# A change to a kernel

A Trainium2 kernel in Tile. Each change is traced through the code before it is run; then its result is given, and at the end why.

## The inputs

The reference program's inputs, by name, type and shape:

~~~text
x: float32 [384, 1024]
src: int32 [6528]
dst: int32 [6528]
edge_type_5: int32 [6528]
L0_gnn_edge_type_weights: float32 [4]
L0_gnn_wq: float32 [1024, 1024]
L0_gnn_bq: float32 [1024]
L0_gnn_wk: float32 [1024, 1024]
L0_gnn_bk: float32 [1024]
L0_gnn_wv: float32 [1024, 1024]
L0_gnn_bv: float32 [1024]
L0_gnn_wiq: float32 [1024, 1024]
L0_gnn_biq: float32 [1024]
L0_gnn_wik: float32 [1024, 1024]
L0_gnn_bik: float32 [1024]
L0_gnn_wiv: float32 [1024, 1024]
L0_gnn_biv: float32 [1024]
L0_gnn_wo: float32 [1024, 1024]
L0_gnn_bo: float32 [1024]
~~~

## The kernel

This version passes the check below.

~~~python
import itertools
from contextlib import ExitStack
import concourse.bass as bass
import concourse.tile as tile
from concourse import mybir
from concourse.masks import make_identity
from concourse._compat import with_exitstack
F32 = mybir.dt.float32
F32R = mybir.dt.float32r
I32 = mybir.dt.int32
F16 = mybir.dt.float16
PSC = 32768.0
AF = mybir.ActivationFunctionType
OP = mybir.AluOpType
AX = mybir.AxisListType
N, D, NT, KT, NP = 384, 1024, 3, 8, 8
E = 6528
EC = E // 128
CELLS = N * N
EPS = 1e-5
@with_exitstack
def gnn_kernel(ctx: ExitStack, tc: tile.TileContext, x, edges, erows, etw, wq, wk, wv, wiq, wik, wiv, wo,
               bcol, bo, out):
    nc = tc.nc
    const = ctx.enter_context(tc.tile_pool(name="const", bufs=1))
    big = ctx.enter_context(tc.tile_pool(name="big", bufs=1))
    wpool = ctx.enter_context(tc.tile_pool(name="wpool", bufs=4))
    work = ctx.enter_context(tc.tile_pool(name="work", bufs=2))
    psum = ctx.enter_context(tc.tile_pool(name="psum", bufs=2, space=bass.MemoryType.PSUM))
    dram = ctx.enter_context(tc.tile_pool(name="dram", bufs=1, space=bass.MemoryType.DRAM))
    ctx.enter_context(tc.manual_schedule())
    EB = 6
    NTAB, RNG = 3, EC // 3
    JI = [0, 1, 3, 5, 8, 11, 14, RNG]
    WARM = (20, 6, 0)
    def bank(tag):
        return psum.tile([128, 512], F32, tag=tag, name=tag, bufs={"g": 3, "a": 1}.get(tag, 2))
    def gtile(tag):
        return big.tile([128, 2, KT, N], F32R, tag=tag, name=tag)
    chunks = [("v", m) for m in range(8)] + [("q", m) for m in range(8)]
    chunks += [("iv", k) for k in range(8)] + [("k", m) for m in range(8)]
    for p in range(8):
        chunks += [("iq", p), ("ik", p)]
    chunks += [("o", k) for k in range(8)]
    W = {"v": wv, "q": wq, "k": wk, "iq": wiq, "ik": wik, "iv": wiv, "o": wo}
    raw, whl = {}, {}
    NCH = len(chunks)
    def load(w):
        if w >= NCH:
            return
        n, m = chunks[w]
        raw[w] = wpool.tile([128, D], F32, tag="raw", name="raw", bufs=4)
        nc.sync.dma_start(raw[w], W[n][m])
    def split_hi(w, dst=None, dve=False):
        if w >= NCH:
            return
        if dst is None:
            t = wpool.tile([128, 2, D], F32R, tag="whl", name="whl", bufs=4)
            dst = (t[:, 0, :], t[:, 1, :])
        whl[w] = dst
        if dve:
            nc.vector.tensor_copy(dst[0], raw[w])
        else:
            nc.scalar.activation(dst[0], raw[w], AF.Copy)
    def split_lo(w, eng=None):
        if w < NCH:
            hi, lo = whl[w]
            (eng or nc.vector).tensor_tensor(lo, raw[w], hi.bitcast(F32), OP.subtract)
    def split(w, lo_eng=None, dst=None, hi_dve=False):
        split_hi(w, dst, hi_dve)
        split_lo(w, lo_eng)
    G3 = gtile("g3")
    xall = G3.bitcast(F32).rearrange("p a k n -> p (a k n)")
    xt = [xall[:, t * D:(t + 1) * D] for t in range(NT)]
    xn = [xall[:, (NT + t) * D:(NT + t + 1) * D] for t in range(NT)]
    ert = work.tile([128, N], F32, tag="e", name="er", bufs=EB)
    er = ert[:, :2 * EC].bitcast(I32)
    for t in range(NT):
        nc.sync.dma_start(xt[t], x[t * 128:(t + 1) * 128, :])
    nc.sync.dma_start(er, erows)
    load(0)
    ed = const.tile([128, 3 * EC], I32, name="ed")
    nc.sync.dma_start(ed, edges)
    load(1)
    bc = const.tile([128, 48], F32, name="bc")
    nc.sync.dma_start(bc, bcol)
    ew = const.tile([128, 4], F32, name="ew")
    nc.sync.dma_start(ew, etw.partition_broadcast(128))
    ident = const.tile([128, 128], F32, name="ident")
    make_identity(nc, ident)
    upper = const.tile([128, 128], F32, name="upper")
    epsc = const.tile([128, 1], F32, name="epsc")
    nc.vector.memset(epsc, EPS / 4)
    sq = const.tile([128, 1], F32, name="sq")
    nc.scalar.activation(sq, epsc, AF.Sqrt)
    key = const.tile([128, EC], F32, name="key")
    cnt = const.tile([128, EC], F32, name="cnt")
    val = const.tile([128, EC], F32, name="val")
    idx = const.tile([128, EC], I32, name="idx")
    w8 = const.tile([128, 12], F32, name="w8")
    tmpe = ed.bitcast(F32).rearrange("p (a c) -> p a c", a=3)
    dump = const.tile([128, 1], F32, name="dump")
    tabs = [dram.tile([CELLS + 128, 1], F32, name=f"tab{g}") for g in range(NTAB)]
    ma = const.tile([128, NT, N], F32, name="ma")
    krow = dram.tile([EC, 128], F32, name="krow")
    zero = work.tile([128, N], F32, tag="e", name="zero", bufs=EB)
    mbt = {}
    def mask_consts():
        nc.gpsimd.memset(upper, 1.0)
        nc.gpsimd.affine_select(upper, upper, pattern=[[1, 128]], compare_op=OP.is_gt, fill=0.0, base=0,
                                channel_multiplier=-1)
        nc.gpsimd.iota(dump.bitcast(I32), pattern=[[0, 1]], base=CELLS, channel_multiplier=1)
        nc.gpsimd.tensor_copy(w8[:, 8:9], dump.bitcast(I32))
        nc.gpsimd.memset(zero, 0.0)
    def mask_fill():
        nc.gpsimd.memset(ma, -3.0e38)
        for j in range(NT):
            nc.gpsimd.tensor_scalar(ma[:, j, j * 128:(j + 1) * 128], ident, 3.0e38, -3.0e38, op0=OP.mult, op1=OP.add)
    def table_clear(g):
        nc.sync.dma_start(tabs[g][:CELLS, :].rearrange("(j p m) o -> p j (m o)", p=128, m=N),
                          zero[:, None, :].to_broadcast([128, NT, N]))
    def mask_floats():
        nc.gpsimd.tensor_copy(ed.bitcast(F32), ed)
    def mask_keys():
        nc.gpsimd.tensor_scalar(tmpe[:, 0, :], tmpe[:, 0, :], float(N), None, op0=OP.mult)
        nc.gpsimd.tensor_tensor(key, tmpe[:, 0, :], tmpe[:, 1, :], OP.add)
    def softplus_a():
        nc.vector.tensor_scalar(w8[:, 0:4], ew, 0.0, None, op0=OP.max)
        nc.vector.scalar_tensor_tensor(w8[:, 4:8], ew, -1.0, ew, op0=OP.mult, op1=OP.min)
    def softplus_b():
        nc.scalar.activation(w8[:, 4:8], w8[:, 4:8], AF.Exp)
        nc.scalar.activation(w8[:, 4:8], w8[:, 4:8], AF.Ln, bias=1.0)
        nc.scalar.activation(sq, epsc, AF.Exp)
    def softplus_c():
        nc.vector.tensor_tensor(w8[:, 4:8], w8[:, 4:8], w8[:, 0:4], OP.add)
        nc.vector.tensor_scalar(w8[:, 4:8], w8[:, 4:8], 8.0, 1.0e-37, op0=OP.mult, op1=OP.max)
    def mask_values():
        t, ty = tmpe[:, 0, :], tmpe[:, 2, :]
        nc.gpsimd.tensor_scalar(val, ty, 0.0, w8[:, 7:8], op0=OP.is_equal, op1=OP.mult)
        for i in range(4):
            nc.gpsimd.tensor_scalar(t, ty, float(i + 1), w8[:, 4 + i:5 + i], op0=OP.is_equal, op1=OP.mult)
            nc.gpsimd.tensor_tensor(val, val, t, OP.add)
    krt = work.tile([128, N], F32, tag="e", name="kr", bufs=EB)
    kf = ert[:, :2 * EC]
    def key_rows():
        nc.gpsimd.tensor_copy(kf, er)
        nc.gpsimd.tensor_scalar(kf[:, :EC], kf[:, :EC], float(N), None, op0=OP.mult)
        nc.gpsimd.tensor_tensor(krt[:, :EC], kf[:, :EC], kf[:, EC:], OP.add)
        nc.sync.dma_start(krow.rearrange("c j -> (c j)").rearrange("(p e) -> p e", p=128), krt[:, :EC])
    rows = {}
    PA = 6
    sc_order = [r * RNG + j for j in range(RNG) for r in range(NTAB)]
    def parts(g):
        return [(r * RNG + g * PA, min(r * RNG + (g + 1) * PA, (r + 1) * RNG)) for r in range(NTAB)]
    krv = {}
    def key_load(g, s):
        if s == 0:
            t = work.tile([128, 2, NT, N], F32, tag="pt", name="rows")
            krv[g] = t.rearrange("p a k n -> p (a k n)")
        c0, c1 = parts(g)[s]
        dst = krv[g][:, s * PA * 128:(s * PA + c1 - c0) * 128]
        for c in range(c0, c1):
            rows[c] = krv[g][:, (s * PA + c - c0) * 128:(s * PA + c - c0 + 1) * 128]
        nc.sync.dma_start(dst, krow[c0:c1, :].rearrange("c j -> (c j)").partition_broadcast(128))
    def mask_base():
        for j in range(NT):
            d = work.tile([128, N], F32, tag="e", name="d", bufs=EB)
            nc.gpsimd.tensor_tensor(d[:, :128], ident, w8[:, 7:8].to_broadcast([128, 128]), OP.mult)
            blk = ma[:, j, j * 128:(j + 1) * 128]
            nc.gpsimd.tensor_tensor(blk, blk, d[:, :128], OP.add)
    def mask_detect(c):
        junk = work.tile([128, 128], mybir.dt.bfloat16, tag="junk", name="junk", bufs=2)
        nc.vector.scalar_tensor_tensor(junk, rows[c], key[:, c:c + 1], upper,
                                       op0=OP.is_equal, op1=OP.mult, accum_out=cnt[:, c:c + 1])
    def mask_index(j0, j1):
        k, n, i, t0 = (a.rearrange("p (r j) -> p r j", r=NTAB)[:, :, j0:j1] for a in (key, cnt, idx, tmpe[:, 0, :]))
        nc.vector.scalar_tensor_tensor(t0, n, 2.0 * CELLS, k, op0=OP.mult, op1=OP.add)
        nc.vector.tensor_scalar(i, t0, w8[:, 8:9], None, op0=OP.min)
    def mask_scatter(i):
        c = sc_order[i]
        nc.gpsimd.indirect_dma_start(out=tabs[c // RNG],
                                     out_offset=bass.IndirectOffsetOnAxis(ap=idx[:, c:c + 1], axis=0),
                                     in_=val[:, c:c + 1], in_offset=None)
    def mask_load(g):
        assert nsc[0] == EC
        if g % 2 == 0:
            mbt["t"] = work.tile([128, 2, NT, N], F32, tag="pt", name="mbs")
        mbt[g] = mbt["t"][:, g % 2, :, :]
        nc.gpsimd.dma_start(mbt[g], tabs[g][:CELLS, :].rearrange("(j p m) o -> p j (m o)", p=128, m=N))
    def mask_select(g):
        nc.vector.copy_predicated(ma, mbt[g].bitcast(I32), mbt[g])
    hT = gtile("g1")
    lnt = work.tile([128, N], F32, tag="e", name="lnt", bufs=EB)
    var, negm, root, vq, inv, rstd = (lnt[:, c:c + NT] for c in (4, 8, 12, 16, 20, 24))
    var = lnt[:, 1:2 * NT:2]
    rrow = work.tile([128, 2, N], F32R, tag="qs", name="rrow").bitcast(F32)[:, 0, :]
    def ln_bn(t, h):
        nc.vector.bn_stats(lnt[:, 30 + 12 * t + 6 * h:36 + 12 * t + 6 * h], xt[t][:, h * 512:(h + 1) * 512])
    def ln_mean(t):
        nc.vector.bn_aggr(lnt[:, 2 * t:2 * t + 2],
                          lnt[:, 30 + 12 * t:42 + 12 * t].rearrange("p (a b) -> p a b", a=2))
        if t < 2:
            nc.scalar.mul(negm[:, t:t + 1], lnt[:, 2 * t:2 * t + 1], -1.0)
    def ln_root():
        nc.scalar.activation(root, var, AF.Sqrt, bias=epsc, scale=0.25)
        nc.scalar.activation(vq, var, AF.Identity, bias=epsc, scale=0.25)
    def ln_rstd():
        nc.vector.reciprocal(inv, root)
        nc.vector.tensor_tensor(inv, inv, vq, OP.mult)
        nc.vector.tensor_tensor(root, root, inv, OP.add)
        nc.vector.reciprocal(rstd, root)
    def ln_row():
        ps = bank("t")
        for t in range(NT):
            nc.tensor.transpose(ps[:, t * 128:(t + 1) * 128], rstd[:, t:t + 1].to_broadcast([128, 128]), ident)
        nc.scalar.activation(rrow, ps[:, :N], AF.Copy)
    def ln_sub(t, c0, c1, eng):
        src, dst = xt[t][:, c0:c1], xn[t][:, c0:c1]
        if eng is nc.scalar:
            nc.scalar.activation(dst, src, AF.Identity, bias=negm[:, t:t + 1])
        elif eng is nc.gpsimd:
            nc.gpsimd.tensor_tensor(dst, src, lnt[:, 2 * t:2 * t + 1].to_broadcast([128, c1 - c0]), OP.subtract)
        else:
            nc.vector.tensor_scalar(dst, src, lnt[:, 2 * t:2 * t + 1], None, op0=OP.subtract)
    def ln_transpose(t):
        pss = []
        for half in range(2):
            ps = bank("st"[half] if t < 2 else "ga"[half])
            for j in range(4):
                k = half * 4 + j
                nc.tensor.transpose(ps[:, j * 128:(j + 1) * 128], xn[t][:, k * 128:(k + 1) * 128], ident)
            pss.append(ps)
        return pss
    def ln_hi(t, half, ps, eng=None):
        hi = hT[:, 0, half * 4:half * 4 + 4, t * 128:(t + 1) * 128]
        if eng is None:
            nc.scalar.activation(hi, ps.rearrange("p (k n) -> p k n", k=4), AF.Relu)
        else:
            eng.tensor_scalar(hi, ps.rearrange("p (k n) -> p k n", k=4), 0.0, None, op0=OP.max)
    def ln_lo(t, half, ps):
        hi = hT[:, 0, half * 4:half * 4 + 4, t * 128:(t + 1) * 128]
        lo = hT[:, 1, half * 4:half * 4 + 4, t * 128:(t + 1) * 128]
        nc.vector.scalar_tensor_tensor(lo, ps.rearrange("p (k n) -> p k n", k=4), 0.0, hi.bitcast(F32),
                                       op0=OP.max, op1=OP.subtract)
    def warm(n):
        for i in range(n):
            ps = bank("g")
            nc.tensor.transpose(ps[:, :128], ident, ident)
    mask_consts()
    warm(WARM[0])
    ln_bn(0, 0)
    ln_bn(0, 1)
    ln_mean(0)
    ln_sub(0, 0, 512, nc.scalar)
    ln_sub(0, 512, D, nc.gpsimd)
    p0 = ln_transpose(0)
    warm(WARM[1])
    ln_bn(1, 0)
    ln_bn(1, 1)
    ln_mean(1)
    ln_sub(1, 0, 512, nc.scalar)
    ln_sub(1, 512, D, nc.gpsimd)
    ln_hi(0, 0, p0[0])
    ln_hi(0, 1, p0[1])
    key_rows()
    load(2)
    load(3)
    for s in range(NTAB):
        key_load(0, s)
    ln_bn(2, 0)
    ln_bn(2, 1)
    ln_mean(2)
    ln_sub(2, 0, 512, nc.vector)
    ln_sub(2, 512, D, nc.vector)
    p1 = ln_transpose(1)
    warm(WARM[2])
    ln_hi(1, 0, p1[0])
    ln_hi(1, 1, p1[1])
    p2 = ln_transpose(2)
    t0 = wpool.tile([128, 2, D], F32R, tag="whl", name="whl", bufs=4)
    whl[0] = (t0[:, 0, :], t0[:, 1, :])
    for c in (slice(0, 512), slice(512, D)):
        nc.scalar.activation(t0[:, 0, c], raw[0][:, c], AF.Copy)
    for c in (slice(0, 512), slice(512, D)):
        nc.gpsimd.tensor_tensor(t0[:, 1, c], raw[0][:, c], t0[:, 0, c].bitcast(F32), OP.subtract)
    load(4)
    ln_hi(2, 0, p2[0], nc.vector)
    ln_hi(2, 1, p2[1])
    ln_root()
    ln_lo(0, 0, p0[0])
    ln_lo(1, 0, p1[0])
    ln_lo(2, 0, p2[0])
    ln_lo(0, 1, p0[1])
    ln_lo(1, 1, p1[1])
    ln_lo(2, 1, p2[1])
    ln_rstd()
    softplus_a()
    mask_floats()
    split(1, nc.gpsimd)
    split_hi(2)
    softplus_b()
    mask_keys()
    def mm3(ps, lhi, llo, rhi, rlo, first, last):
        nc.tensor.matmul(ps, lhi, rhi, start=first, stop=False)
        nc.tensor.matmul(ps, lhi, rlo, start=False, stop=False)
        nc.tensor.matmul(ps, llo, rhi, start=False, stop=last)
    def colmm(ps, w, src, k):
        hi, lo = whl[w]
        mm3(ps[:, :N], hi[:, k * 128:(k + 1) * 128], lo[:, k * 128:(k + 1) * 128],
            src[:, 0, k, :], src[:, 1, k, :], k == 0, k == KT - 1)
    def evac(ps, hi, lo, bias):
        nc.scalar.activation(hi, ps[:, :N], AF.Identity, bias=bias)
        nc.vector.scalar_tensor_tensor(lo, ps[:, :N], bias, hi.bitcast(F32), op0=OP.add, op1=OP.subtract)
    def evac_row(ps, hi, lo, bias):
        f = work.tile([128, N], F32, tag="e", name="f", bufs=EB)
        nc.vector.tensor_tensor(f, ps[:, :N], rrow, OP.mult)
        nc.scalar.activation(hi, f, AF.Identity, bias=bias)
        post.append(lambda: nc.vector.scalar_tensor_tensor(lo, f, bias, hi.bitcast(F32), op0=OP.add, op1=OP.subtract))
    w = 0
    pend, post = [], []
    def flush(last=False):
        while pend:
            pend.pop(0)()
        while last and post:
            post.pop(0)()
    def slot_head(w):
        if w > 0:
            split_hi(w + 2)
        if w != 1:
            flush()
        split_lo(w + 2)
        while post:
            post.pop(0)()
        load(w + 5)
    def proj(src, dst, bidx, extra=None):
        nonlocal w
        for m in range(8):
            slot_head(w)
            ps = bank("g")
            if w == 0:
                al = (0, N)
                for a, b, ks, (n0, n1) in ((0, 0, range(KT), (0, 256)), (0, 0, range(KT), (256, N)),
                                           (1, 0, range(4), al), (0, 1, range(4), al), (1, 0, range(4, KT), al),
                                           (0, 1, range(4, KT), al)):
                    for k in ks:
                        nc.tensor.matmul(ps[:, n0:n1], whl[0][a][:, k * 128:(k + 1) * 128], src[:, b, k, n0:n1],
                                         start=(a == b == k == n0 == 0), stop=(b == 1 and k == KT - 1))
            else:
                for k in range(KT):
                    colmm(ps, w, src, k)
                    if w == 1 and k == 3:
                        ln_row()
                        flush()
                    if w == 28 and k == 3:
                        v2_scale()
            pend.append(lambda ps=ps, m=m: evac_row(ps, dst[:, 0, m, :], dst[:, 1, m, :],
                                                bc[:, bidx * 8 + m:bidx * 8 + m + 1]))
            if extra:
                extra(m)
            w += 1
    def extra_v(m):
        detect(m)
    def detect(s):
        if s == 0:
            softplus_c()
            mask_values()
        if s < NTAB:
            table_clear(s)
        if 3 <= s < 6:
            key_load(1, s - 3)
        if 9 <= s < 12:
            key_load(2, s - 9)
        detects((0, 3, 6)[s] if s < 3 else 2)
        if s >= 3:
            scatters(2)
        residual(s - 8)
    res = big.tile([128, NT, D], F32, tag="g5", name="res")
    xb = [res[:, t, :] for t in range(NT)]
    bob = {}
    def residual(k):
        if k == 0:
            t = work.tile([128, 2, 2, N], F32R, tag="ks", name="bot")
            bob["b"] = t.bitcast(F32).rearrange("p a k n -> p (a k n)")[:, 0:D]
            nc.sync.dma_start(bob["b"], bo.partition_broadcast(128))
        if 1 <= k < 4:
            nc.sync.dma_start(xb[k - 1], x[(k - 1) * 128:k * 128, :])
    def residual_add(i):
        y = res[:, i // 2, i % 2 * 512:i % 2 * 512 + 512]
        nc.gpsimd.tensor_tensor(y, y, bob["b"][:, i % 2 * 512:i % 2 * 512 + 512], OP.add)
    nde = [0]
    def detects(n):
        for i in range(nde[0], min(EC, nde[0] + n)):
            mask_detect(sc_order[i])
            if i + 1 == NTAB * JI[1]:
                mask_index(JI.pop(0), JI[0])
            nde[0] = i + 1
    def extra_q(m):
        detect(8 + m)
    nsc = [0]
    def scatters(n):
        for _ in range(n):
            if nsc[0] < EC:
                mask_scatter(nsc[0])
                nsc[0] += 1
    vT = gtile("g2")
    proj(hT, vT, 2, extra_v)
    qT = gtile("g3")
    proj(hT, qT, 0, extra_q)
    vhl = big.tile([128, NT, 2 * NP, 2, 64], F16, tag="g4", name="vhl")
    vmax = const.tile([128, 8], F32, name="vmax")
    vsc = const.tile([128, 4], F32, name="vsc")
    top, up, down = vsc[:, 0:1], vsc[:, 1:2], vsc[:, 2:3]
    accs = [bank("ststag"[i]) for i in range(6)]
    for k in range(8):
        slot_head(w)
        hi, lo = whl[w]
        for t in range(NT):
            for h in range(2):
                mm3(accs[t * 2 + h], vT[:, 0, k, t * 128:(t + 1) * 128], vT[:, 1, k, t * 128:(t + 1) * 128],
                    hi[:, h * 512:(h + 1) * 512], lo[:, h * 512:(h + 1) * 512], k == 0, k == KT - 1)
        detects(2)
        scatters(2)
        if k == 6:
            mask_fill()
            mask_base()
        w += 1
    def v2_early():
        t = work.tile([128, 2, N], F32R, tag="nat", name="tv", bufs=2)
        tv = t.bitcast(F32).rearrange("p a n -> p (a n)")[:, :512]
        nc.scalar.activation(tv, accs[5], AF.Copy)
        accs[5] = tv
    def v2_max(i):
        nc.vector.tensor_reduce(vmax[:, i:i + 1], accs[i], axis=AX.X, op=OP.max, apply_absolute_value=True)
    def v2_top():
        nc.vector.tensor_reduce(top, vmax[:, 0:6], axis=AX.X, op=OP.max)
        nc.vector.tensor_scalar(top, top, 1.0e-30, None, op0=OP.max)
    def v2_scale():
        ps = bank("g")
        nc.tensor.transpose(ps[:, :128], top.to_broadcast([128, 128]), ident)
        nc.vector.tensor_reduce(top, ps[:, :128], axis=AX.X, op=OP.max)
        nc.vector.tensor_scalar(down.bitcast(I32), top.bitcast(I32), 0x7F800000, None, op0=OP.bitwise_and)
        nc.vector.tensor_scalar(down, down, 2.0 ** -14, None, op0=OP.mult)
        nc.vector.reciprocal(up, down)
        nc.vector.tensor_scalar(down, down, 1.0 / PSC, None, op0=OP.mult)
    def v2_evac(i):
        t, h = divmod(i, 2)
        hi, lo = (vhl[:, t, h * 8:h * 8 + 8, s, :] for s in range(2))
        a = accs[i].rearrange("p (a b) -> p a b", a=8)
        nc.scalar.activation(hi, a, AF.Copy, scale=up)
        post.append(lambda: nc.vector.scalar_tensor_tensor(lo, a, up, hi, op0=OP.mult, op1=OP.subtract))
    def extra_k(m):
        if m < 3:
            pend.extend((lambda i=i: v2_max(i)) for i in ((5, 0), (1, 2), (3, 4))[m])
        if m == 0:
            pend.append(v2_early)
        if m == 2:
            pend.append(v2_top)
        if 4 <= m < 7:
            pend.extend((lambda i=i: v2_evac(i)) for i in ((5, 0), (1, 2), (3, 4))[m - 4])
        scatters(2)
        if m >= 5:
            mask_load(m - 5)
        if m >= 2:
            residual_add(m - 2)
    kT = gtile("g2")
    proj(hT, kT, 1, extra_k)
    flush(True)
    ao = gtile("g1")
    stacks = {}
    gps = {}
    def qk_done(w):
        n, p = chunks[w]
        q2 = nc.scalar if p == 0 else nc.sync
        nat = work.tile([128, 2, N], F32R, tag="nat", name="nat", bufs=2)
        evac(gps[w], nat[:, 0, :], nat[:, 1, :], bc[:, (3 if n == "iq" else 4) * 8 + p:(3 if n == "iq" else 4) * 8 + p + 1])
        nf = nat.bitcast(F32)
        if n == "iq":
            qs = work.tile([128, 2, N], F32R, tag="qs", name="qs")
            qf = qs.bitcast(F32)
            nc.sync.dma_start(qf[0:64, 0, :], nf[0:64, 0, :])
            q2.dma_start(qf[64:128, 0, :], nf[0:64, 1, :])
            nc.sync.dma_start(qf[0:64, 1, :], nf[64:128, 1, :])
            q2.dma_start(qf[64:128, 1, :], nf[64:128, 0, :])
            stacks["q", p] = qs
        else:
            ks = work.tile([128, 2, 2, N], F32R, tag="ks", name="ks")
            kf = ks.bitcast(F32)
            for o in range(2):
                for r in range(2):
                    (q2 if r else nc.sync).dma_start(kf[r * 64:(r + 1) * 64, o, :, :], nf[o * 64:(o + 1) * 64, :, :])
            stacks["k", p] = ks
    tasks, later = [], []
    def run_later():
        for f in later[:]:
            f()
        later.clear()
    def run_tasks():
        while tasks:
            tasks.pop(0)()
    def qk_head(w):
        if pendq:
            pendq.pop(0)()
        if 0 < w - W0 < NTAB:
            mask_select(w - W0)
        split_hi(w + 2)
        eng = nc.gpsimd if (w + 2) % 2 == PAR else None
        if eng is None and now[0] >= 0:
            later.append(lambda: split_lo(w + 2))
        else:
            split_lo(w + 2, eng)
        load(w + 5)
        if w == W0:
            mask_select(0)
    def fill_qk():
        nonlocal w
        for p in range(8):
            for n in ("iq", "ik"):
                tasks.append(lambda w=w: qk_head(w))
                if now[0] < 0:
                    run_tasks()
                gps[w] = bank("g")
                src = qT if n == "iq" else kT
                for k in range(KT):
                    colmm(gps[w], w, src, k)
                    yield 3
                pendq.append(lambda w=w: qk_done(w))
                w += 1
        tasks.append(lambda: pendq.pop(0)())
    pendq = []
    W0 = 32
    WO = NCH - 8
    DT = (0,)
    PRE, RATE, RATE_O, RATE_E = 84, 7.9, 8, 8
    WSTEPS = (36, 38, 42, 44, 47, 51)
    PAR, OPOOL, ODVE = 1, (2, 3, 4, 6), (2,)
    otile = {}
    oacc = {}
    KH = 4
    def wo_prep(k):
        dst = None
        if k == 4:
            otile[0] = gtile("g3").rearrange("p a k n -> p (a k n)")
        if 4 <= k < 7:
            g, b = otile[0], (k - 4) * 2048
            dst = (g[:, b:b + 1024], g[:, b + 1024:b + 2048])
        split_hi(WO + k, dst, k in ODVE)
        if k in OPOOL:
            split_lo(WO + k, nc.gpsimd)
        else:
            later.append(lambda: split_lo(WO + k))
        load(WO + k + 3)
    def omm(t, h, k, c=(0, 512)):
        hi, lo = (a[:, h * 512 + c[0]:h * 512 + c[1]] for a in whl[WO + k])
        mm3(oacc[t, h][:, c[0]:c[1]], ao[:, 0, k, t * 128:(t + 1) * 128], ao[:, 1, k, t * 128:(t + 1) * 128],
            hi, lo, k in (0, KH), k in (KH - 1, KT - 1))
    OT = [(0, 0), (0, 1), (1, 0), (1, 1), (2, 0), (2, 1)]
    OREADY = 18
    now = [-1]
    wready = [0, 0] + [99] * 6
    def ysum(a, c=(0, 512)):
        t, h = OT[a]
        y = xb[t][:, h * 512 + c[0]:h * 512 + c[1]]
        nc.vector.tensor_tensor(y, oacc[t, h][:, c[0]:c[1]], y, OP.add)
        return y
    ysums = []
    def flush_y(n=6):
        for _ in range(min(n, len(ysums))):
            ysum(ysums.pop(0))
    def fill_o():
        first = [(a, k) for c in (0, 2) for a in range(3) for k in (c, c + 1)]
        first += [(a, k) for a in range(3, 6) for k in range(KH)]
        for a, k in first:
            while now[0] < wready[k] or now[0] < 6 * k + OREADY:
                yield 0
            if k == 0:
                oacc[OT[a]] = bank("g")
            omm(*OT[a], k)
            if k == KH - 1:
                ysums.append(a)
            yield 4
        bank_step = (0, 0, 0, 49, 50)
        todo = [(a, k) for k in range(KH, 7) for a in (0, 1, 3, 4, 2)]
        while todo:
            ready = [q for q in todo if now[0] >= max(6 * q[1] + OREADY, wready[q[1]], bank_step[q[0]])]
            if not ready:
                yield 0
                continue
            a, k = ready[0]
            todo.remove(ready[0])
            if k == KH:
                oacc[OT[a]] = bank("gggss"[a])
            omm(*OT[a], k)
            yield 4
    st_ps, es, sts, tps, avs, aof = {}, {}, {}, {}, {}, {}
    S = 48
    def do_S(i):
        h, t = divmod(i, 3)
        p, o = divmod(h, 2)
        qs, ks = stacks["q", p], stacks["k", p]
        ps = st_ps[i] = bank("s")
        for s in range(2):
            nc.tensor.matmul(ps[:, :N], qs[:, o, t * 128:(t + 1) * 128], ks[:, o, s, :], start=(s == 0), stop=(s == 1))
    def do_ttr(i):
        t = i % 3
        e = es[i] = work.tile([128, N], F32, tag="e", name="e", bufs=EB)
        s = sts[i] = work.tile([128, 4], F32, tag="s", name="s", bufs=12)
        nc.vector.tensor_tensor_reduce(e, st_ps.pop(i)[:, :N], ma[:, t, :], -0.125, 3.0e38, OP.add, OP.min, s[:, 0:1])
    def do_exp(i):
        s = sts[i]
        nc.scalar.activation(es[i], es[i], AF.Exp, bias=s[:, 0:1], scale=-1.0, accum_out=s[:, 1:2])
    ptv, plv = [], []
    def pt_setup():
        for _ in range(2):
            f = work.tile([128, 2, NT, N], F32, tag="pt", name="pt").rearrange("p a k n -> p (a k n)").bitcast(F16)
            ptv.extend(f[:, j * 6 * N:(j + 1) * 6 * N].rearrange("p (c n) -> p c n", c=6) for j in range(2))
        f = ptv.pop()
        plv.extend(f[:, 2 * j:2 * j + 2, :] for j in range(3))
    def do_norm(i):
        s = sts[i]
        nc.vector.reciprocal(s[:, 2:3], s[:, 1:2])
        if i % 3 in DT:
            nc.vector.tensor_scalar(s[:, 2:3], s[:, 2:3], PSC, None, op0=OP.mult)
        else:
            nc.gpsimd.tensor_tensor(es[i], es[i], s[:, 2:3].to_broadcast([128, N]), OP.mult)
    planes = {}
    def do_high(i):
        planes[i] = plv[i // 3 % 3]
        nc.scalar.activation(planes[i][:, 0, :], es[i], AF.Copy, scale=sts[i][:, 2:3])
    def do_low(i):
        pl = planes[i]
        nc.vector.scalar_tensor_tensor(pl[:, 1, :], es.pop(i), sts[i][:, 2:3], pl[:, 0, :], op0=OP.mult, op1=OP.subtract)
    def do_turn(i):
        h, t = divmod(i, 3)
        nc.sync.dma_start_transpose(ptv[h % 3][:, :, t * 128:(t + 1) * 128],
                                    planes.pop(i).rearrange("p a n -> p (a n)"))
    def turn_mm(i):
        ps = tps[i] = bank("t")
        for k in range(3):
            nc.tensor.transpose(ps[:, k * 128:(k + 1) * 128], es[i][:, k * 128:(k + 1) * 128], ident)
            yield
    def do_pt(i):
        h, t = divmod(i, 3)
        pt = ptv[h % 3]
        hi, lo = (pt[:, s * 3:s * 3 + 3, t * 128:(t + 1) * 128] for s in range(2))
        pv = tps.pop(i)[:, :N].rearrange("p (k n) -> p k n", k=3)
        nc.scalar.activation(hi, pv, AF.Copy, scale=PSC)
        later.append(lambda: nc.vector.scalar_tensor_tensor(lo, pv, PSC, hi, op0=OP.mult, op1=OP.subtract))
    def av_mm(h):
        ps = avs[h] = bank("a")
        for k in range(3):
            for s in range(2):
                nc.tensor.matmul(ps[:, :N], vhl[:, k, h, :, :], ptv[h % 3][:, 3 * s + k, :],
                                 start=(k == 0 and s == 0), stop=(k == 2 and s == 1))
                yield
    def turns_and_av(tiles, heads):
        a, b = ([g(x) for x in xs] for g, xs in ((turn_mm, tiles), (av_mm, heads)))
        a, b = (itertools.chain(*x) for x in (a, b))
        end = object()
        while True:
            x, y = next(a, end), next(b, end)
            if x is end and y is end:
                return
    def do_ao(h):
        p, o = divmod(h, 2)
        if o == 0:
            aof[p] = work.tile([128, N], F32, tag="aof", name="aof")
        tmp = work.tile([128, N], F32, tag="aot", name="aot", bufs=1)
        ps = avs.pop(h)
        m, l = slice(o * 64, o * 64 + 64), slice(64 - o * 64, 128 - o * 64)
        nc.scalar.activation(tmp[m, :], ps[l, :N], AF.Identity, scale=down[l], bias=bc[m, 40 + p:41 + p])
        dst = aof[p][m, :]
        later.append(lambda: nc.vector.scalar_tensor_tensor(dst, ps[m, :N], down[m], tmp[m, :], op0=OP.mult, op1=OP.add))
    def do_aos(h):
        p = h // 2
        nc.scalar.activation(ao[:, 0, p, :], aof[p], AF.Copy)
        nc.gpsimd.tensor_tensor(ao[:, 1, p, :], aof[p], ao[:, 0, p, :].bitcast(F32), OP.subtract)
    gens = [fill_qk(), fill_o()]
    credit = [0.0]
    def fill(n):
        credit[0] += n
        while credit[0] > 0 and gens:
            try:
                c = next(gens[0])
            except StopIteration:
                gens.pop(0)
                continue
            if c == 0:
                credit[0] = 0.0
                return
            credit[0] -= c
    fill(PRE)
    pt_setup()
    wp = 2
    t_at, a_at = {}, {}
    for h in range(16):
        for t in (1, 2):
            t_at.setdefault(3 * h + 7 if h < 15 else 3 * h + 5 + t, []).append(3 * h + t)
        a_at[3 * h + 10 if h < 15 else 3 * h + 9] = h
    for i in range(S + 12):
        now[0] = i
        r = RATE if len(gens) == 2 else RATE_O if i < S else RATE_E
        fill(r / 2)
        if i < S:
            do_S(i)
        fill(r / 2)
        if 0 <= i - 1 < S:
            do_ttr(i - 1)
        run_later()
        if 0 <= i - 4 < S and (i - 4) % 3 in DT:
            do_low(i - 4)
        if 0 <= i - 2 < S:
            do_exp(i - 2)
        if 0 <= i - 3 < S:
            do_norm(i - 3)
            if (i - 3) % 3 in DT:
                do_high(i - 3)
        turns_and_av(t_at.get(i, []), [a_at[i]] if i in a_at else [])
        for x in t_at.get(i - 1, []):
            do_pt(x)
        if i - 1 in a_at:
            do_ao(a_at[i - 1])
        if a_at.get(i - 3, 0) % 2:
            do_aos(a_at[i - 3])
        run_tasks()
        if 0 <= i - 4 < S and (i - 4) % 3 in DT:
            do_turn(i - 4)
        if i in WSTEPS:
            wo_prep(wp)
            wready[wp] = i + 2
            wp += 1
        flush_y()
    while gens:
        now[0] = 999
        fill(999)
    flush_y()
    def finish(a, c=(0, 512)):
        t, h = OT[a]
        y = ysum(a, c)
        nc.sync.dma_start(out[t * 128:(t + 1) * 128, h * 512 + c[0]:h * 512 + c[1]], y)
    for a in range(5):
        omm(*OT[a], 7)
        finish(a)
    for c in ((0, 256), (256, 512)):
        oacc[OT[5]] = bank("t")
        for k in range(KH, 8):
            omm(*OT[5], k, c)
        finish(5, c)
def kernel(x, src, dst, edge_type_5, L0_gnn_edge_type_weights, L0_gnn_wq, L0_gnn_bq, L0_gnn_wk, L0_gnn_bk,
           L0_gnn_wv, L0_gnn_bv, L0_gnn_wiq, L0_gnn_biq, L0_gnn_wik, L0_gnn_bik, L0_gnn_wiv, L0_gnn_biv,
           L0_gnn_wo, L0_gnn_bo):
    import numpy as np
    import concourse.bacc as bacc
    from concourse.bass_utils import run_bass_kernel_spmd
    def rows(w):
        return np.ascontiguousarray(np.asarray(w).reshape(8, 128, 8, 128).transpose(0, 3, 2, 1)).reshape(8, 128, 1024)
    def cols(w):
        return np.ascontiguousarray(np.asarray(w).T).reshape(8, 128, 1024)
    ins = {
        "x": np.asarray(x),
        "edges": np.ascontiguousarray(np.concatenate(
            [np.asarray(a).reshape(EC, 128).T for a in (src, dst, edge_type_5)], axis=1)),
        "erows": np.ascontiguousarray(np.concatenate([np.asarray(a).reshape(128, EC) for a in (src, dst)], axis=1)),
        "etw": np.asarray(L0_gnn_edge_type_weights),
        "wq": rows(L0_gnn_wq), "wk": rows(L0_gnn_wk), "wv": rows(L0_gnn_wv),
        "wiq": rows(L0_gnn_wiq), "wik": rows(L0_gnn_wik),
        "wiv": cols(L0_gnn_wiv), "wo": cols(L0_gnn_wo),
        "bcol": np.ascontiguousarray(np.concatenate(
            [np.asarray(b).reshape(8, 128).T for b in (L0_gnn_bq, L0_gnn_bk, L0_gnn_bv, L0_gnn_biq, L0_gnn_bik, L0_gnn_biv)],
            axis=1)),
        "bo": np.asarray(L0_gnn_bo),
    }
    nc = bacc.Bacc("TRN2", target_bir_lowering=False, num_devices=1)
    arrays, args = {}, []
    for name, a in ins.items():
        arrays[f"in_{name}_dram"] = a
        args.append(nc.dram_tensor(f"in_{name}_dram", a.shape, mybir.dt.from_np(a.dtype), kind="ExternalInput").ap())
    args.append(nc.dram_tensor("out_0_dram", (N, D), F32, kind="ExternalOutput").ap())
    with tile.TileContext(nc) as tc:
        gnn_kernel(tc, *args)
    r = run_bass_kernel_spmd(nc, [arrays], core_ids=[0])
    return r.results[0]["out_0_dram"]
~~~

## The check

Each version is built for the chip and then run in the instruction-level simulator with its race detector on. The run must end, and the outputs must be finite and agree with the reference within bounds. A version can fail by a data race, a semaphore race, a deadlock, NaN or inf, wrong values, a read of memory that it has not written, or a refusal by the build. The simulator fills memory that was never written with NaN and refuses most reads of bytes that still belong to an earlier tile. Tile gives a tile its slot at its first write; tiles of one tag take their slots in the order in which the code first writes them, while other ready work may be reordered; a deadlock over slots is found when the kernel is built.

## Change 1, to the kernel above

~~~diff
--- before.py
+++ after.py
@@ -10,6 +10,8 @@
 I32 = mybir.dt.int32
 F16 = mybir.dt.float16
 PSC = 32768.0
+HSC = 1024.0
+BF16 = mybir.dt.bfloat16
 AF = mybir.ActivationFunctionType
 OP = mybir.AluOpType
 AX = mybir.AxisListType
@@ -37,8 +39,8 @@
         return psum.tile([128, 512], F32, tag=tag, name=tag, bufs={"g": 3, "a": 1}.get(tag, 2))
     def gtile(tag):
         return big.tile([128, 2, KT, N], F32R, tag=tag, name=tag)
-    chunks = [("v", m) for m in range(8)] + [("q", m) for m in range(8)]
-    chunks += [("iv", k) for k in range(8)] + [("k", m) for m in range(8)]
+    chunks = [("v", m) for m in range(8)] + [("iv", k) for k in range(8)]
+    chunks += [("q", m) for m in range(8)] + [("k", m) for m in range(8)]
     for p in range(8):
         chunks += [("iq", p), ("ik", p)]
     chunks += [("o", k) for k in range(8)]
@@ -51,8 +53,37 @@
         n, m = chunks[w]
         raw[w] = wpool.tile([128, D], F32, tag="raw", name="raw", bufs=4)
         nc.sync.dma_start(raw[w], W[n][m])
+    def scaled(w):
+        return w < NCH and chunks[w][0] in ("q", "k")
+    wsc = const.tile([128, 5, 4], F32, name="wsc")
+    wl1, wup, wdown = (wsc[:, c, :] for c in range(3))
+    wl1b, ones = (wsc[:, c, :].bitcast(BF16)[:, 0:4] for c in (3, 4))
+    ones = ones[:, 0:1]
+    def scan(w):
+        if not scaled(w):
+            return
+        c = slice(w % 4, w % 4 + 1)
+        t = wpool.tile([128, 2, D], F32R, tag="whl", name="whl", bufs=4)
+        p = t.bitcast(F16).rearrange("p a n -> p (a n)")
+        whl[w] = (p[:, 0:D], p[:, D:2 * D])
+        junk = t.bitcast(BF16).rearrange("p a n -> p (a n)")[:, 2 * D:3 * D]
+        nc.scalar.activation(junk, raw[w], AF.Abs, accum_out=wl1[:, c])
+        nc.vector.tensor_copy(wl1b[:, c], wl1[:, c])
+    def scan_sum(w):
+        if not scaled(w):
+            return
+        c = slice(w % 4, w % 4 + 1)
+        ps = bank("g")
+        nc.tensor.matmul(ps[:, 0:1], ones.to_broadcast([128, 128]), wl1b[:, c], start=True, stop=True)
+        nc.vector.tensor_scalar(wdown[:, c].bitcast(I32), ps[:, 0:1].bitcast(I32), 0x7F800000, None, op0=OP.bitwise_and)
+        nc.vector.tensor_scalar(wdown[:, c], wdown[:, c], 1.0e-30, 2.0 ** -14, op0=OP.max, op1=OP.mult)
+        nc.vector.reciprocal(wup[:, c], wdown[:, c])
+        nc.vector.tensor_scalar(wdown[:, c], wdown[:, c], 1.0 / HSC, None, op0=OP.mult)
     def split_hi(w, dst=None, dve=False):
         if w >= NCH:
+            return
+        if scaled(w):
+            nc.scalar.activation(whl[w][0], raw[w], AF.Copy, scale=wup[:, w % 4:w % 4 + 1])
             return
         if dst is None:
             t = wpool.tile([128, 2, D], F32R, tag="whl", name="whl", bufs=4)
@@ -63,7 +94,10 @@
         else:
             nc.scalar.activation(dst[0], raw[w], AF.Copy)
     def split_lo(w, eng=None):
-        if w < NCH:
+        if scaled(w):
+            hi, lo = whl[w]
+            nc.vector.scalar_tensor_tensor(lo, raw[w], wup[:, w % 4:w % 4 + 1], hi, op0=OP.mult, op1=OP.subtract)
+        elif w < NCH:
             hi, lo = whl[w]
             (eng or nc.vector).tensor_tensor(lo, raw[w], hi.bitcast(F32), OP.subtract)
     def split(w, lo_eng=None, dst=None, hi_dve=False):
@@ -89,9 +123,9 @@
     ident = const.tile([128, 128], F32, name="ident")
     make_identity(nc, ident)
     upper = const.tile([128, 128], F32, name="upper")
-    epsc = const.tile([128, 1], F32, name="epsc")
+    small = const.tile([128, 4], F32, name="small")
+    epsc, sq, dump = (small[:, c:c + 1] for c in range(3))
     nc.vector.memset(epsc, EPS / 4)
-    sq = const.tile([128, 1], F32, name="sq")
     nc.scalar.activation(sq, epsc, AF.Sqrt)
     key = const.tile([128, EC], F32, name="key")
     cnt = const.tile([128, EC], F32, name="cnt")
@@ -99,7 +133,6 @@
     idx = const.tile([128, EC], I32, name="idx")
     w8 = const.tile([128, 12], F32, name="w8")
     tmpe = ed.bitcast(F32).rearrange("p (a c) -> p a c", a=3)
-    dump = const.tile([128, 1], F32, name="dump")
     tabs = [dram.tile([CELLS + 128, 1], F32, name=f"tab{g}") for g in range(NTAB)]
     ma = const.tile([128, NT, N], F32, name="ma")
     krow = dram.tile([EC, 128], F32, name="krow")
@@ -107,6 +140,7 @@
     mbt = {}
     def mask_consts():
         nc.gpsimd.memset(upper, 1.0)
+        nc.gpsimd.memset(ones, 1.0)
         nc.gpsimd.affine_select(upper, upper, pattern=[[1, 128]], compare_op=OP.is_gt, fill=0.0, base=0,
                                 channel_multiplier=-1)
         nc.gpsimd.iota(dump.bitcast(I32), pattern=[[0, 1]], base=CELLS, channel_multiplier=1)
@@ -316,6 +350,18 @@
         nc.vector.tensor_tensor(f, ps[:, :N], rrow, OP.mult)
         nc.scalar.activation(hi, f, AF.Identity, bias=bias)
         post.append(lambda: nc.vector.scalar_tensor_tensor(lo, f, bias, hi.bitcast(F32), op0=OP.add, op1=OP.subtract))
+    def evac_scaled(ps, hi, lo, bias, c):
+        f = work.tile([128, N], F32, tag="e", name="f", bufs=EB)
+        nc.vector.tensor_scalar(f, ps[:, :N], wdown[:, c:c + 1], bias, op0=OP.mult, op1=OP.add)
+        nc.scalar.activation(hi, f, AF.Copy)
+        post.append(lambda: nc.vector.tensor_tensor(lo, f, hi.bitcast(F32), OP.subtract))
+    def norm_planes(k):
+        f = work.tile([128, N], F32, tag="e", name="f", bufs=EB)
+        hb = hT.bitcast(F32)
+        nc.gpsimd.tensor_tensor(f, hb[:, 0, k, :], hb[:, 1, k, :], OP.add)
+        nc.vector.scalar_tensor_tensor(f, f, HSC, rrow, op0=OP.mult, op1=OP.mult)
+        nc.scalar.activation(h16[:, 0, k, :], f, AF.Copy)
+        post.append(lambda: nc.vector.tensor_tensor(h16[:, 1, k, :], f, h16[:, 0, k, :], OP.subtract))
     w = 0
     pend, post = [], []
     def flush(last=False):
@@ -332,6 +378,7 @@
         while post:
             post.pop(0)()
         load(w + 5)
+        scan(w + 3)
     def proj(src, dst, bidx, extra=None):
         nonlocal w
         for m in range(8):
@@ -351,10 +398,15 @@
                     if w == 1 and k == 3:
                         ln_row()
                         flush()
-                    if w == 28 and k == 3:
+                    if w == 20 and k == 3:
                         v2_scale()
-            pend.append(lambda ps=ps, m=m: evac_row(ps, dst[:, 0, m, :], dst[:, 1, m, :],
-                                                bc[:, bidx * 8 + m:bidx * 8 + m + 1]))
+            scan_sum(w + 3)
+            if scaled(w):
+                pend.append(lambda ps=ps, m=m, w=w: evac_scaled(ps, dst[:, 0, m, :], dst[:, 1, m, :],
+                                                                bc[:, bidx * 8 + m:bidx * 8 + m + 1], w % 4))
+            else:
+                pend.append(lambda ps=ps, m=m: evac_row(ps, dst[:, 0, m, :], dst[:, 1, m, :],
+                                                        bc[:, bidx * 8 + m:bidx * 8 + m + 1]))
             if extra:
                 extra(m)
             w += 1
@@ -394,8 +446,8 @@
             if i + 1 == NTAB * JI[1]:
                 mask_index(JI.pop(0), JI[0])
             nde[0] = i + 1
-    def extra_q(m):
-        detect(8 + m)
+    def extra_iv(k):
+        detect(8 + k)
     nsc = [0]
     def scatters(n):
         for _ in range(n):
@@ -404,8 +456,8 @@
                 nsc[0] += 1
     vT = gtile("g2")
     proj(hT, vT, 2, extra_v)
-    qT = gtile("g3")
-    proj(hT, qT, 0, extra_q)
+    h16 = gtile("g3").bitcast(F16).rearrange("p a k n -> p (a k n)")[:, :2 * KT * N]
+    h16 = h16.rearrange("p (a k n) -> p a k n", a=2, k=KT)
     vhl = big.tile([128, NT, 2 * NP, 2, 64], F16, tag="g4", name="vhl")
     vmax = const.tile([128, 8], F32, name="vmax")
     vsc = const.tile([128, 4], F32, name="vsc")
@@ -418,11 +470,9 @@
             for h in range(2):
                 mm3(accs[t * 2 + h], vT[:, 0, k, t * 128:(t + 1) * 128], vT[:, 1, k, t * 128:(t + 1) * 128],
                     hi[:, h * 512:(h + 1) * 512], lo[:, h * 512:(h + 1) * 512], k == 0, k == KT - 1)
-        detects(2)
-        scatters(2)
-        if k == 6:
-            mask_fill()
-            mask_base()
+        scan_sum(w + 3)
+        norm_planes(k)
+        extra_iv(k)
         w += 1
     def v2_early():
         t = work.tile([128, 2, N], F32R, tag="nat", name="tv", bufs=2)
@@ -448,7 +498,7 @@
         a = accs[i].rearrange("p (a b) -> p a b", a=8)
         nc.scalar.activation(hi, a, AF.Copy, scale=up)
         post.append(lambda: nc.vector.scalar_tensor_tensor(lo, a, up, hi, op0=OP.mult, op1=OP.subtract))
-    def extra_k(m):
+    def extra_q(m):
         if m < 3:
             pend.extend((lambda i=i: v2_max(i)) for i in ((5, 0), (1, 2), (3, 4))[m])
         if m == 0:
@@ -457,15 +507,23 @@
             pend.append(v2_top)
         if 4 <= m < 7:
             pend.extend((lambda i=i: v2_evac(i)) for i in ((5, 0), (1, 2), (3, 4))[m - 4])
+        detects(2)
+        scatters(2)
+        if m == 6:
+            mask_fill()
+            mask_base()
+    def extra_k(m):
         scatters(2)
         if m >= 5:
             mask_load(m - 5)
         if m >= 2:
             residual_add(m - 2)
+    qT = gtile("g1")
+    proj(h16, qT, 0, extra_q)
     kT = gtile("g2")
-    proj(hT, kT, 1, extra_k)
+    proj(h16, kT, 1, extra_k)
     flush(True)
-    ao = gtile("g1")
+    ao = gtile("g3")
     stacks = {}
     gps = {}
     def qk_done(w):
@@ -539,7 +597,7 @@
     def wo_prep(k):
         dst = None
         if k == 4:
-            otile[0] = gtile("g3").rearrange("p a k n -> p (a k n)")
+            otile[0] = gtile("g1").rearrange("p a k n -> p (a k n)")
         if 4 <= k < 7:
             g, b = otile[0], (k - 4) * 2048
             dst = (g[:, b:b + 1024], g[:, b + 1024:b + 2048])
~~~

### Trace

1. Diff in order.
   - New constants `HSC` and `BF16`.
   - Chunk order becomes v 0-7, iv 8-15, q 16-23, k 24-31; iq/ik still start at 32.
   - New tile `wsc` [128,5,4], with views `wl1`, `wup`, `wdown`, `wl1b`, `ones`.
   - New `scan` (tag whl, ACT and DVE) and `scan_sum` (bank g, PE and DVE).
   - `split_hi`/`split_lo` gain scaled fp16 branches.
   - `epsc`, `sq`, `dump` merge into `small`; `ones` is memset in `mask_consts`.
   - New `evac_scaled` and `norm_planes` (tag e, `h16` in g3).
   - `slot_head` ends with `scan(w + 3)`; `v2_scale` moves to w == 20.
   - `qT` goes to g1, `ao` to g3, `otile` to g1. The extras are re-dealt among iv, q and k.

2. Loads and the raw ring (4 buffers). Slot w issues `load(w + 5)`, which takes the buffer of chunk w+1. That chunk was last read by `split_lo(w + 1)` in slot w-1. `scan(w + 3)` reads a chunk loaded in slot w-2. At w = 13, chunk 16 was loaded in slot 11 and is scanned now; at w = 28, chunk 31 was loaded in slot 26. The raw ring holds.

3. Tag whl, 4 buffers. Could the earlier claim by `scan` block? Slot 13 first writes whl 15 in `split_hi(15)`, then whl 16 in `scan(16)`. Four live tiles would be 13, 14, 15, 16; chunk 12 ended with slot 12's matmuls, so its buffer returns. In slot 14 `split_hi(16)` claims nothing and `scan(17)` takes the buffer of 13. In slot 29 `scan(32)` returns early, and slot 30 claims 32 after 28 is dead. The ACT wait is on earlier PE work only, so no cycle forms.

4. Bytes inside the whl tile. It has 4096 two-byte elements: hi 0..1023, lo 1024..2047, junk 2048..3071. They are disjoint, and junk is never read. The scaled `whl[w]` is set by `scan` one slot before `split_hi` reads it.

5. The `wsc` columns, c = w % 4. For w = 16: the L1 sum and `wl1b` come in slot 13's head, `scan_sum(16)` runs in slot 13 after the matmuls, and `wup` is read in slot 14's head. `wdown` is read by `evac_scaled` at slot 17's head. The next user of column 0 is chunk 20: `scan(20)` ends slot 17's head and `scan_sum(20)` comes later in slot 17, both after `flush()`. For w = 31, `flush(True)` empties it with no later scan. Only the written column is ever read, and `ones` is memset in `mask_consts` before everything.

6. `scan_sum` operands. Stationary is `ones` broadcast to [128,128] bf16, moving is `wl1b[:, c]` [128,1] bf16, and the output is fp32 in PSUM. Both operands share a dtype. The Trainium skill (SBUF page) requires a start at a multiple of the element size; 2-byte offsets satisfy it. DVE reads one column of PSUM as 4-byte words and writes SBUF. `start=True` clears bits only in its own bank.

7. Bank g, 3 buffers, with `accs[5]` live from slot 8. Does the new use starve it? Slot 8: `ps(7)` is evacuated in the head before `accs[5]` is written. Slots 13, 14, 15 each take a scan bank that DVE reads at once, leaving accs[5] plus short-lived banks. Slot 16: accs[5], `ps(16)`, scan 19, three in all. Slot 17's head flushes `evac_scaled(16)`, `v2_max(5)` and `v2_early`, so `ps(17)` finds room. A strict rotation would hand scan 18 the bank of accs[5]; if slots are taken from a free pool, scan 18 takes an already read bank. Slot 20: `ps(20)`, the `v2_scale` bank and scan 23; `ps(21)` follows the flush of 20. No cycle is shown.

8. Order of v2 work. `v2_max` runs at m = 0..2, flushed by slot 19's head with `v2_top`. `v2_scale` in slot 20 after k == 3 makes `up`; `v2_evac` is queued at m = 4..6 and flushed in slots 21..23. The s, t and a banks are not claimed by others until attention. `tv` in nat lives until slot 21, before any `nat` of `qk_done`.

9. Big buffers. `h16` is first written in slot 8; the old g3 holder `xall` was finished before the projections. hT (g1) is last read by `norm_planes(7)` in slot 15, and qT is first written at slot 17's head. vT (g2) ends in slot 15; kT starts at slot 25's head. `ao` in g3 follows slot 31's matmuls. `otile` in g1 replaces qT at step 42, where g3 replaced qT before, with the same reader order. The h16 view is 12288 fp16 elements cut to 6144 = 2·8·384, which is correct.

10. Is every plane ready for `proj(h16, ...)`? `norm_planes(7)` queues its lo through `post`; `slot_head(16)` drains `post` before the slot's matmuls. `f` and `k` are bound per call. `rrow` was written in slot 1. The gpsimd add touches only SBUF. Tag e holds at most two f per slot, with `zero` and `krt` released early.

11. Values. The power of two P of the chunk's L1 sum gives wup = 2^14/P, so any |w|·wup stays below 2^15, inside fp16; the mean is 0.125 to 0.25. The lo part near 1e-4 meets the subnormal step 6e-8, a relative loss of about 2e-7. bf16 rounding of the partial sums barely moves P and leaves overflow margin. The activations are 1024·relu(x-mean)·rstd, some 5000 at most. `wdown` divides by 1024 and undoes both scales; rstd is now in h16, so dropping `rrow` from the q and k evacuations is right. Bias is added after scaling, as before.

12. Mask counts. Detects: 9 + 13·2 = 35, plus 16 in q = 51. Scatters: 26 + 16 = 42, plus 12 by k's m = 5 = 54, capped at 51, so the assert in `mask_load` holds. `mask_fill`/`mask_base` in slot 22 precede the selects at 32 onward.

13. Space, in bytes per partition padded to 32.
   - const before: 640+192+32+512+512+96+896+64+4608+32+32 = 7616.
   - big: 3·24576+12288+12288 = 98304.
   - wpool: 16384+32768 = 49152.
   - work: 9216+18432+512+6144+6144+12288+384+3072+1536 = 57728.
   - Total before: 212800. The change adds 96 + 32 and drops 96, giving 212832 against about 208 KiB. It barely fits; any hidden constant of the builder is not printed.

14. `small` columns: epsc by DVE, sq by ACT, dump by gpsimd, all disjoint words. Two pointer scalars in `evac_scaled` are both fp32, so they share a dtype, which the skill's VectorE page demands.

15. Weighing. The tightest points are the nearly full space of step 13 and the g banks while `accs[5]` is held. The riskiest new access is `scan_sum`'s rewrite of `wdown[:, c]`, closed by `flush()` in `slot_head` running before the scan of the same column. No fault follows from the printed lines; the forecast is a pass.

Verdict before the run: it passes the check (chance of passing: 82 in 100).

### Result

The version passed the check.

## Why change 1 passed

A near version deadlocked:

~~~text
DeadlockException: Deadlock detected!
Tile raw_955 (needed by I-956, InstDMACopy from kernel.py::55) is waiting for a slot of tag 'raw' (without tag= or offset=, a tile's tag is its name) of pool 'wpool' (bufs=4); all of that tag's slots are held by raw_783, raw_823, raw_861, raw_907.
Tile t_884 (needed by I-885, InstMatmult from kernel.py::77) is waiting for a slot of tag 't' (without tag= or offset=, a tile's tag is its name) of pool 'psum' (bufs=2); all of that tag's slots are held by t_648, t_650.
If the tiles on a line above must be live at the same time, raise bufs= for their tag or give some of them another tag.
  line 836, in kernel: with tile.TileContext(nc) as tc:
~~~

From that version to this one:

~~~diff
--- before.py
+++ after.py
@@ -74,5 +74,5 @@
             return
         c = slice(w % 4, w % 4 + 1)
-        ps = bank("t")
+        ps = bank("g")
         nc.tensor.matmul(ps[:, 0:1], ones.to_broadcast([128, 128]), wl1b[:, c], start=True, stop=True)
         nc.vector.tensor_scalar(wdown[:, c].bitcast(I32), ps[:, 0:1].bitcast(I32), 0x7F800000, None, op0=OP.bitwise_and)
~~~

The most fragile place is the PSUM bank that `scan_sum` claims while the six `accs` are live. `accs = [bank("ststag"[i]) for i in range(6)]` takes both `s` banks, both `t` banks, the only `a` bank and one of three `g` banks from slot 8. Those in `t`, `accs[1]` and `accs[3]`, are last read by `v2_evac` and its queued lo part, flushed in slots 22 and 23. The first real `scan_sum` is chunk 16's, in slot 13.

The near version wrote `ps = bank("t")` there. Its message says `t_884`, needed by an `InstMatmult`, waits while `t_648` and `t_650` hold the tag; these are likely `accs[1]` and `accs[3]`. Their release stands later in the code, and `tc.manual_schedule()` keeps each engine in that order, so nothing can free a slot. The wait of `raw_955` is likely a consequence: scaled chunks need `wup` before `split_hi` and `split_lo` can free their raw buffers.

`ps = bank("g")` leaves two banks beside `accs[5]`. Slots 13 to 15 need one more each. Slot 16 needs `ps(16)` and the scan of chunk 19, three in all. The head of slot 17 then flushes `evac_scaled`, `v2_max` and `v2_early`, which frees `accs[5]`.

The deciding rule is slots per tag, held until the last reader; it comes from the message and the code's bank counts.

On a chip. No chip run of this version is shown, and a pass in the simulator leaves that open.

The trace in hindsight. The forecast was right. Step 7 decided it: it counted `accs[5]`, `ps(16)` and the scan of chunk 19 as three `g` banks and found the flush in slot 17 that frees the first two; the scan bank is free once DVE has read it. Step 8 adds that `s`, `t` and `a` stay with the v2 work, which is what the near version ran into.

The const total of 7616, the sum of 212832, 51 detects and 54 scatter calls capped at 51 all hold.

Step 7 rested in part on a free pool rather than a strict rotation, and step 13 left open a hidden constant of the builder. The pass settles both doubts for this build.

To carry over. When a change adds a PSUM tile inside a stretch where long-lived accumulators are open, count the banks of its tag that those accumulators hold, and, under `tc.manual_schedule()`, check that each release needed stands before the new claim in the code.
